# A change to a kernel

A Trainium2 kernel in raw Bass. Each change is traced through the code before it is run; then its result is given, and at the end why.

## The inputs

From the reference program:

~~~python
kernel_name = 'mk_conv_seq_d4_conv_nchw256_r4_8ed606'
~~~

The reference program's inputs, by name, type and shape:

~~~text
x: float32 [16, 64, 16, 16]
L0_conv_wq: float32 [64, 64]
L0_conv_bq: float32 [64]
L0_conv_wk: float32 [64, 64]
L0_conv_bk: float32 [64]
L0_conv_wv: float32 [64, 64]
L0_conv_bv: float32 [64]
L1_conv_w_off: float32 [27, 64, 3, 3]
L1_conv_b_off: float32 [27]
L1_conv_w_dcn: float32 [64, 64, 3, 3]
L1_conv_b_dcn: float32 [64]
L1_conv_gamma: float32 [64]
L1_conv_beta: float32 [64]
L1_conv_running_mean: float32 [64]
L1_conv_running_var: float32 [64]
L2_conv_wq: float32 [64, 64]
L2_conv_bq: float32 [64]
L2_conv_wk: float32 [64, 64]
L2_conv_bk: float32 [64]
L2_conv_wv: float32 [64, 64]
L2_conv_bv: float32 [64]
L2_conv_wp: float32 [64, 64]
L2_conv_bp: float32 [64]
L3_conv_ln1_w: float32 [64]
L3_conv_ln1_b: float32 [64]
L3_conv_dw_w: float32 [3, 3, 1, 64]
L3_conv_dw_b: float32 [64]
L3_conv_lr_dw_w: float32 [5, 1, 64]
L3_conv_lr_dw_b: float32 [64]
L3_conv_lr_g_w: float32 [64, 64]
L3_conv_lr_g_b: float32 [64]
L3_conv_rl_dw_w: float32 [5, 1, 64]
L3_conv_rl_dw_b: float32 [64]
L3_conv_rl_g_w: float32 [64, 64]
L3_conv_rl_g_b: float32 [64]
L3_conv_tb_dw_w: float32 [5, 1, 64]
L3_conv_tb_dw_b: float32 [64]
L3_conv_tb_g_w: float32 [64, 64]
L3_conv_tb_g_b: float32 [64]
L3_conv_bt_dw_w: float32 [5, 1, 64]
L3_conv_bt_dw_b: float32 [64]
L3_conv_bt_g_w: float32 [64, 64]
L3_conv_bt_g_b: float32 [64]
L3_conv_fuse_w: float32 [64, 64]
L3_conv_fuse_b: float32 [64]
L3_conv_ln2_w: float32 [64]
L3_conv_ln2_b: float32 [64]
L3_conv_ff1_w: float32 [256, 64]
L3_conv_ff1_b: float32 [256]
L3_conv_ff2_w: float32 [64, 128]
L3_conv_ff2_b: float32 [64]
~~~

## The kernel

This version passes the check below. Parts that the changes do not touch are left out, as marked.

~~~python
from contextlib import ExitStack
import numpy as np
import concourse.bass as bass
from concourse import mybir
F32 = mybir.dt.float32
F16 = mybir.dt.float16
ALU = mybir.AluOpType
ACT = mybir.ActivationFunctionType
AX_X = mybir.AxisListType.X
IMAGES, C, H, W = 16, 64, 16, 16
PIX = H * W
PAIRS = IMAGES // 2
P = 128
HALVES = PIX // P
HALF_ROWS = H // HALVES
TAPS = 9
AXES = 2 * TAPS
# ... lines 18 to 22 left out
PW = W + 2
SW = W + 4
UNIT = float(2 ** 12)
BN_EPS, LN_EPS = 1e-5, 1e-6
QK_SCALE = float(C) ** -0.5
# ... lines 28 to 34 stand in the diff
AT, PACK = {}, 0
# ... lines 36 to 51 stand in the diff
        def sb(name, shape, dt=F32):
            return ctx.enter_context(nc.sbuf_tensor("sb_" + name, shape, dt))
        def bank(name):
            return ctx.enter_context(nc.psum_tensor("ps_" + name, [P, 512], F32))
        def sem(name):
# ... lines 57 to 65 stand in the diff
        ff1_bh = sb("ff1_bh", [P, 1])
        x_in = sb("x_in", [P, PIX])
        qk_sb = sb("qk", [P, HALVES, 2, 2, C])
# ... lines 69 to 75 left out
        mix = sb("mix", [P, P])
        mix_b = sb("mix_b", [P, 1])
        x1 = sb("x1", [P, PIX])
        x1_pad = sb("x1_pad", [P, H + 2, PW])
        off = sb("off", [P, P])
# ... lines 81 to 83 left out
        hat = sb("hat", [P, 4, AXES, H])
# ... lines 85 to 88 left out
        wt = [[sb(f"wt{i}{h}", [P, 2 * PIX]) for h in range(HALVES)] for i in range(2)]
        smp = [sb(f"smp{i}", [P, PIX]) for i in range(2)]
        x2 = sb("x2", [P, PIX])
        q2 = sb("q2", [P, PIX])
        k2 = sb("k2", [P, PIX])
        v2 = sb("v2", [P, HALVES, P])
        b_max = [sb(f"b_max{b}", [P, HALVES]) for b in range(2)]
        b_neg = [sb(f"b_neg{b}", [P, HALVES]) for b in range(2)]
        b_sum = [sb(f"b_sum{b}", [P, HALVES]) for b in range(2)]
        b_rec = [sb(f"b_rec{b}", [P, HALVES]) for b in range(2)]
# ... lines 99 to 108 stand in the diff
        prod = [sb(f"prod{d}", [P, PIX]) for d in range(SCANS)]
        g_tmp = [sb(f"g_tmp{i}", [P, PIX]) for i in range(2)]
# ... lines 111 to 119 left out
        def part(name, rows=P):
            a, b = AT[name]
            return par_sb[0:rows, a:b]
        def col(name, i=0):
            a = AT[name][0] + i
            return par_sb[:, a:a + 1]
        def image(ap):
            return ap.rearrange("p (h w) -> p h w", h=H)
        yb = [bank(f"yb{h}") for h in range(HALVES)]
        xb = bank("xb")
        sm = [bank(f"sm{i}") for i in range(2)]
        cv = bank("cv")
# ... lines 132 to 140 stand in the diff
            if name not in S:
                S[name] = sem(name)
            return S[name]
        names_a = ["qk_mm", "qk_ok", "attn_mm", "a_max_ok", "a_neg_ok", "a_exp_ok", "a_rec_ok", "a_nrm_ok",
                   "at_mm", "at_ok", "mix_mm", "mix_ok", "x1_mm", "x1_ok", "x1_pad_ok", "off_mm", "off_ok",
                   "pos_mm", "pos_ok", "tanh_ok", "msk_ok", "dist_ok", "abs_ok", "hat_ok", "hat_y_ok",
# ... lines 147 to 154 stand in the diff
        names_b += [f"{e}{b}" for b in range(2) for e in ("logit_mm", "max_ok", "neg_ok", "exp_ok", "rec_ok",
                                                         "nrm_ok", "et_mm", "et_ok")]
        names_c = ["fuse_mm", "x4_ok", "st2_ok", "mv2_ok", "var2_ok", "rstd2_ok", "g2_ok", "h2_ok", "z2_ok",
                   "ff_mm0", "ff_mm1", "ff_act0", "ff_act1", "ff_u0", "ff_u1", "out_mm", "y_out_ok"]
        for name in names_a + names_m + names_b + names_c:
            ev(name)
        def tap(n, k):
            return n * TAPS - TAPS + (k + 1)
        def slot(n, s):
# ... lines 164 to 174 stand in the diff
            iteration(2, True, True, True, False)
            iteration(3, True, True, True, True)
            with eng.Fori(4, PAIRS) as n:
# ... lines 178 to 181 left out
        def walk(eng, steps_a, steps_b, steps_c, main, n, do_a, do_m, do_b, do_c, last_a):
# ... lines 183 to 200 left out
            if do_m:
                main(n, SLOTS)
# ... lines 203 to 214 stand in the diff
                sp.dma_start(out[n - 1, :, :], y_out[:, :]).then_inc(stored, 16)
            for n in range(1, 4):
                load(n)
            with sp.Fori(4, PAIRS) as n:
# ... lines 219 to 222 left out
            sp.wait_ge(stored, 16 * PAIRS)
        @block.tensor
# ... lines 225 to 230 stand in the diff
                for h in range(HALVES):
                    mm = nc.tensor.matmul(ma[:, 2 * P * h:2 * P * (h + 1)], x_in[:, P * h:P * (h + 1)],
                                          part("qk_w"), start=True, stop=True)
                mm.then_inc(ev("qk_mm"), 1)
            def attn(n):
                pe.wait_ge(ev("qk_ok"), n)
                for h in range(HALVES):
                    for b in range(2):
                        mm = nc.tensor.matmul(ma[C * b:C * (b + 1), 0:C], qk_sb[:, h, b, 0, :], qk_sb[:, h, b, 1, :],
                                              start=(h == 0), stop=(h == HALVES - 1))
                mm.then_inc(ev("attn_mm"), 1)
            def attn_t(n):
                settle(pe)
# ... lines 244 to 249 stand in the diff
                nc.tensor.matmul(ma[:, P:P + 1], at_sb[:, :], par_sb[0:C, b - 1:b], start=True, stop=True)\
                    .then_inc(ev("mix_mm"), 1)
            def x1_step(n):
                pe.wait_ge(ev("mix_ok"), n)
# ... lines 254 to 260 stand in the diff
                        r = t // 3 + HALF_ROWS * h
                        mm = nc.tensor.matmul(ma[C * h:C * (h + 1), 0:P],
                                              par_sb[:, a + 2 * OM * t:a + 2 * OM * (t + 1)],
                                              x1_pad[:, r:r + HALF_ROWS, t % 3:t % 3 + W],
                                              start=(t == 0), stop=(t == TAPS - 1))
                mm.then_inc(ev("off_mm"), 1)
            def off_t(n):
                pe.wait_ge(ev("off_ok"), n)
                nc.tensor.transpose(ma[:, 0:P], off[:, :], ident).then_inc(ev("pos_mm"), 1)
# ... lines 270 to 275 stand in the diff
                    else:
                        pe.wait_ge(ev(f"hats_ok{index - 1}"), n)
                    for g in range(g0, g1):
                        for b in range(2):
                            for h in range(HALVES):
                                at = 2 * PIX * (g - g0) + PIX * b + P * h
                                mm = nc.tensor.transpose(ma16[:, at:at + P], parts[:, 2 * h + b, 4 * g:4 * g + 4, :, :],
                                                         ident16)
                    mm.then_inc(ev(f"tr_mm{index}"), 1)
                return step
            def x1_t(n):
                pe.wait_ge(ev("hats_ok2"), n)
                pe.wait_ge(ev("x1_ok"), n)
                for h in range(HALVES):
                    mm = nc.tensor.transpose(ma[:, P * h:P * (h + 1)], x1[:, P * h:P * (h + 1)], ident)
                mm.then_inc(ev("x1t_mm"), 1)
            def spread(n, s):
                k, h = divmod(s, 2)
                g, odd = divmod(k, 2)
                if h == 0:
                    if k % 4 == 0:
                        pe.wait_ge(ev(f"hats_ok{k // 4}"), n)
                    wait_past(pe, ev("xe_ok"), tap(n, k - 1))
                    nc.tensor.matmul(xb[:, :], sel_sb[:, P * (1 + odd):P * (2 + odd)], hats[:, g, :],
                                     start=True, stop=True).then_inc(ev("xb_mm"), 1)
                wait_past(pe, ev("wt_ok"), slot(n, s - 2))
                nc.tensor.matmul(yb[h][:, :], sel_sb[:, P * (3 + 2 * odd + h):P * (4 + 2 * odd + h)], hats[:, g, :],
                                 start=True, stop=True).then_inc(ev("yb_mm"), 1)
# ... lines 304 to 309 stand in the diff
                                 start=(k == 0), stop=(k == TAPS - 1)).then_inc(ev("conv_mm"), 1)
            def main(n, s):
                if s == SLOTS:
                    conv(n, TAPS - 1)
# ... lines 314 to 322 left out
                for b in range(2):
                    mm = nc.tensor.matmul(sm[k % 2][C * b:C * (b + 1), 0:PIX], x1t[:, h, C * b:C * (b + 1)],
                                          wt[k % 2][h][:, PIX * b:PIX * (b + 1)], start=(h == 0), stop=(h == HALVES - 1))
                if h == 1:
                    mm.then_inc(ev("smp_mm"), 1)
                if h == 1 and k >= 1:
# ... lines 329 to 350 stand in the diff
                    mm.then_inc(ev(f"logit_mm{b}"), 1)
                return step
# ... lines 353 to 363 stand in the diff
                                                     b_nrm[b][:, h, P * j:P * (j + 1)], ident)
                    mm.then_inc(ev(f"et_mm{b}"), 1)
# ... lines 366 to 395 stand in the diff
                                              y_pad[:, 2:2 + H, 2:2 + W], start=True, stop=True)
                    mm.then_inc(ev(f"gate_mm{i}"), 1)
# ... lines 398 to 412 stand in the diff
                                              par_sb[C * b:C * (b + 1), a + HID * j:a + HID * (j + 1)],
                                              z2[C * b:C * (b + 1), :], start=True, stop=True)
# ... lines 415 to 421 stand in the diff
                    mm = nc.tensor.matmul(mb[C * b:C * (b + 1), 0:PIX], ff2_h[:, :], ff_u[b][:, :],
                                          start=True, stop=True)
                mm.then_inc(ev("out_mm"), 1)
# ... lines 425 to 444 stand in the diff
            def attn(n):
                act.wait_ge(ev("a_neg_ok"), n)
                nc.scalar.activation(a_exp[:, :], ma[:, 0:C], ACT.Exp, bias=a_neg[:, 0:1], scale=QK_SCALE,
                                     accum_out=a_sum[:, 0:1]).then_inc(ev("a_exp_ok"), 1)
            def attn_t(n):
# ... lines 450 to 461 stand in the diff
            def off_t(n):
                act.wait_ge(ev("pos_ok"), n)
                nc.scalar.activation(msk[:, :, :], ma[:, 0:4 * OM].rearrange("p (g m) -> p g m", m=OM)[:, :, AXES:AXES + TAPS],
                                     ACT.Tanh, scale=0.5).then_inc(ev("tanh_ok"), 1)
            def hat_step(n):
# ... lines 467 to 469 left out
            def split(n):
# ... lines 471 to 474 left out
            def tr(g0, g1, index):
                def step(n):
                    act.wait_ge(ev(f"tr_mm{index}"), n)
                    k = 2 * PIX * (g1 - g0)
                    nc.scalar.activation(hats[:, g0:g1, :].rearrange("p g q -> p (g q)"), ma16[:, 0:k], ACT.Copy)\
                        .then_inc(ev(f"hats_ok{index}"), 1)
# ... lines 481 to 489 left out
            def columns(n, k):
                act.wait_ge(ev("xb_mm"), tap(n, k))
                wait_past(act, ev("wt_ok"), slot(n, 2 * k - 3))
                nc.scalar.activation(xe[k % 2][:, :], xb[:, :], ACT.Copy).then_inc(ev("xe_ok"), 1)
# ... lines 494 to 499 stand in the diff
                    return
# ... lines 501 to 505 left out
            def qk2(n):
                act.wait_ge(ev("qk2_mm"), n)
                nc.scalar.activation(q2[:, :], mb[:, 0:PIX], ACT.Identity, bias=col("q_b"))
                nc.scalar.activation(k2[:, :], mb[:, PIX:2 * PIX], ACT.Identity, bias=col("k_b"))\
                    .then_inc(ev("qk2_ok"), 1)
            def soft(b):
                def step(n):
                    act.wait_ge(ev(f"neg_ok{b}"), n)
                    for h in range(HALVES):
                        last = nc.scalar.activation(b_exp[b][:, h, :], mb[:, PIX * h:PIX * (h + 1)], ACT.Exp,
                                                    bias=b_neg[b][:, h:h + 1], scale=QK_SCALE,
                                                    accum_out=b_sum[b][:, h:h + 1])
                    last.then_inc(ev(f"exp_ok{b}"), 1)
                return step
            def e_transpose(b):
                def step(n):
                    act.wait_ge(ev(f"et_mm{b}"), n)
# ... lines 523 to 535 stand in the diff
                    for j in range(2):
                        d = 2 * i + j
                        last = nc.scalar.activation(gates[:, d, :], mb[:, PIX * j:PIX * (j + 1)], ACT.Tanh,
                                                    bias=gate_bh[:, d:d + 1], scale=0.5)
                    last.then_inc(ev(f"gate_ok{i}"), 1)
                return step
            def ff(b):
                def step(n, nb):
                    act.wait_ge(ev(f"ff_mm{b}"), n)
                    nc.scalar.activation(ff_a[b][:, :], mb[:, 0:PIX], ACT.Identity, bias=col("ff1_b", 0))
                    nc.scalar.activation(ff_g[b][:, :], mb[:, PIX:2 * PIX], ACT.Tanh, bias=ff1_bh[:, 0:1], scale=0.5)\
                        .then_inc(ev(f"ff_act{b}"), 1)
                return step
# ... lines 549 to 570 stand in the diff
            def qk(n):
                dve.wait_ge(ev("qk_mm"), n)
                nc.vector.tensor_tensor(qk_sb[:, :, :, :, :].rearrange("p h b k c -> p h (b k c)"),
                                        ma[:, :].rearrange("p (h c) -> p h c", h=HALVES),
                                        part("qk_b").unsqueeze(1).to_broadcast([P, HALVES, 2 * P]),
                                        ALU.add).then_inc(ev("qk_ok"), 1)
            def attn(n):
                dve.wait_ge(ev("attn_mm"), n)
                nc.vector.tensor_reduce(a_max[:, :], ma[:, 0:C], AX_X, ALU.max).then_inc(ev("a_max_ok"), 1)
# ... lines 580 to 582 left out
            def attn_norm(n):
# ... lines 584 to 586 left out
                nc.vector.tensor_scalar(a_nrm[:, :], a_exp[:, :], a_rec[:, 0:1], None, ALU.mult)\
                    .then_inc(ev("a_nrm_ok"), 1)
            def x1_step(n):
# ... lines 590 to 596 stand in the diff
                    in0=ma[:, 0:4 * OM].rearrange("p (g m) -> p g m", m=OM)[:, :, 0:AXES], scalar=UNIT,
                    in1=part("base").rearrange("p (g a) -> p g a", g=4), op0=ALU.mult, op1=ALU.add)\
                    .then_inc(ev("pos_ok"), 1)
            def hat_step(n):
                dve.wait_ge(ev("tanh_ok"), n)
                nc.vector.tensor_scalar(msk[:, :, :], msk[:, :, :], 1.0, None, ALU.add).then_inc(ev("msk_ok"), 1)
            def hat_y(n):
# ... lines 604 to 616 left out
            def weights(n, s):
                k, h = divmod(s, 2)
                dve.wait_ge(ev("yb_mm"), slot(n, s))
                if h == 0:
# ... lines 621 to 631 stand in the diff
                    nc.vector.tensor_reduce(b_max[b][:, :], mb[:, :].rearrange("p (h j) -> p h j", h=HALVES), AX_X,
                                            ALU.max).then_inc(ev(f"max_ok{b}"), 1)
                    dve.wait_ge(ev(f"max_ok{b}"), n)
                    nc.vector.tensor_scalar(b_neg[b][:, :], b_max[b][:, :], -QK_SCALE, None, ALU.mult)\
                        .then_inc(ev(f"neg_ok{b}"), 1)
                return step
            def soft(b):
                def step(n):
                    dve.wait_ge(ev(f"exp_ok{b}"), n)
                    nc.vector.reciprocal(b_rec[b][:, :], b_sum[b][:, :]).then_inc(ev(f"rec_ok{b}"), 1)
                    dve.wait_ge(ev(f"rec_ok{b}"), n)
                    for h in range(HALVES):
                        last = nc.vector.tensor_scalar(b_nrm[b][:, h, :], b_exp[b][:, h, :], b_rec[b][:, h:h + 1], None,
                                                       ALU.mult)
                    last.then_inc(ev(f"nrm_ok{b}"), 1)
                return step
            def stats(src, st, mv, n, st_ok, mv_ok):
                nc.vector.bn_stats(st[:, :], src[:, :]).then_inc(ev(st_ok), 1)
                settle(dve)
                dve.wait_ge(ev(st_ok), n)
# ... lines 652 to 658 stand in the diff
            def ln1(n):
# ... lines 660 to 665 stand in the diff
                a = d * KS
                nc.vector.tensor_scalar(image(acc[d][0][:, :]), window(d, 0), col("scan_w", a), col("scan_b", d),
                                        ALU.mult, ALU.add).then_inc(ev(f"scan{d}"), 1)
                for j in range(1, KS):
                    dve.wait_ge(ev(f"scan{d}"), scan_count(n, j - 1))
                    nc.vector.scalar_tensor_tensor(out=image(acc[d][j % 2][:, :]), in0=window(d, j),
                                                   scalar=col("scan_w", a + j), in1=image(acc[d][(j - 1) % 2][:, :]),
                                                   op0=ALU.mult, op1=ALU.add).then_inc(ev(f"scan{d}"), 1)
# ... lines 674 to 679 left out
            def scan(d):
                def step(n, nb):
                    if d == 0:
                        dve.wait_ge(ev("y_ok"), n)
# ... lines 684 to 690 left out
            def fuse(n, nb):
                dve.wait_ge(ev("fuse_mm"), n)
                nc.vector.scalar_tensor_tensor(out=x4[:, :], in0=mb[:, 0:PIX], scalar=col("fuse_b"), in1=x3[:, :],
                                               op0=ALU.add, op1=ALU.add).then_inc(ev("x4_ok"), 1)
                dve.wait_ge(ev("x4_ok"), n)
                stats(x4, st2, mv2, n, "st2_ok", "mv2_ok")
            def ln2(n, nb):
# ... lines 698 to 700 left out
            def ff(b):
                def step(n, nb):
                    dve.wait_ge(ev(f"ff_act{b}"), n)
                    nc.vector.scalar_tensor_tensor(out=ff_u[b][:, :], in0=ff_g[b][:, :], scalar=1.0, in1=ff_a[b][:, :],
                                                   op0=ALU.add, op1=ALU.mult).then_inc(ev(f"ff_u{b}"), 1)
                return step
            def ff2(n, nb):
                dve.wait_ge(ev("out_mm"), n)
                dve.wait_ge(stored, 16 * n - 16)
                nc.vector.scalar_tensor_tensor(out=y_out[:, :], in0=mb[:, 0:PIX], scalar=col("ff2_b"), in1=x4[:, :],
# ... lines 711 to 721 stand in the diff
            nc.vector.memset(mix[:, :], 0.0).then_inc(zero_ok, 1)
# ... lines 723 to 739 stand in the diff
                    .then_inc(ev("dist_ok"), 1)
            def split(n):
                pool.wait_ge(ev("high_ok"), n)
                nc.gpsimd.tensor_tensor(parts[:, :, 0:AXES, 1, :], hat[:, :, :, :], parts[:, :, 0:AXES, 0, :],
                                        ALU.subtract).then_inc(ev("low_ok"), 1)
            def norm(src_mv, scl, gain, mv_ok, var_ok, rstd_ok, g_ok, h_ok):
                def step(n, *_):
# ... lines 747 to 751 left out
                    nc.gpsimd.tensor_tensor(scl[:, 1:2], scl[:, 0:1], half[:, :], ALU.pow).then_inc(ev(rstd_ok), 1)
                    pool.wait_ge(ev(rstd_ok), n)
                    nc.gpsimd.tensor_tensor(scl[:, 2:3], scl[:, 1:2], col(gain, 0), ALU.mult).then_inc(ev(g_ok), 1)
                    settle(pool)
                    pool.wait_ge(ev(g_ok), n)
                    nc.gpsimd.tensor_scalar(scl[:, 3:4], src_mv[:, 0:1], scl[:, 2:3], col(gain, 1), ALU.mult,
                                            ALU.subtract).then_inc(ev(h_ok), 1)
                return step
            def scan3(n, nb):
                d = 3
                settle(pool)
                pool.wait_ge(ev("y_ok"), n)
                a = d * KS
                nc.gpsimd.tensor_scalar(image(acc[d][0][:, :]), y_pad[:, 0:H, 2:2 + W], col("scan_w", a),
                                        col("scan_b", d), ALU.mult, ALU.add).then_inc(ev(f"scan{d}"), 1)
                for j in range(1, KS):
                    nc.gpsimd.tensor_scalar(image(g_tmp[j % 2][:, :]), y_pad[:, j:j + H, 2:2 + W], col("scan_w", a + j),
                                            0.0, ALU.mult, ALU.add).then_inc(ev("term"), 1)
# ... lines 770 to 773 left out
            def scan_end(n, nb):
                pool.wait_ge(ev("prod1"), n)
                nc.gpsimd.tensor_tensor(o_a[:, :], prod[0][:, :], prod[1][:, :], ALU.add).then_inc(ev("o_a"), 1)
                pool.wait_ge(ev("prod3"), n)
                nc.gpsimd.tensor_tensor(o_b[:, :], prod[2][:, :], prod[3][:, :], ALU.add).then_inc(ev("o_b"), 1)
# ... lines 779 to 808 stand in the diff
    wt = lambda w: np.ascontiguousarray(w.T)
    def twice(m):
        k, n = m.shape
        out = np.zeros((2, k, 2, n), f)
        out[0, :, 0], out[1, :, 1] = m, m
        return out.reshape(2 * k, 2 * n)
# ... lines 815 to 817 left out
    def spread(v):
        return np.broadcast_to(np.asarray(v).reshape(1, -1), (P, np.asarray(v).size))
# ... lines 820 to 833 left out
    d["iota"] = spread(np.arange(H, dtype=f) * f(UNIT))
    w = a["L1_conv_w_dcn"].reshape(C, C, TAPS).transpose(2, 1, 0)
    d["dcn_w"] = np.concatenate([twice(w[t]) for t in range(TAPS)], 1)
# ... lines 837 to 845 stand in the diff
    d["dw_b"] = both(a["L3_conv_dw_b"])
    taps = [a[f"L3_conv_{n}_dw_w"].reshape(KS, C)[::r] for n, r in (("lr", 1), ("rl", -1), ("tb", 1), ("bt", -1))]
    d["scan_w"] = both(np.concatenate(taps, 0).T)
# ... lines 849 to 859 left out
    return np.ascontiguousarray(np.concatenate([np.asarray(d[n], f).reshape(P, k) for n, k in PARTS], 1))
# ... lines 861 to 886 left out
~~~

## The check

Each version is built for the chip and then run in the instruction-level simulator with its race detector on. The run must end, and the outputs must be finite and agree with the reference within bounds. A version can fail by a data race, a semaphore race, a deadlock, NaN or inf, wrong values, a read of memory that it has not written, or a refusal by the build. The simulator fills memory that was never written with NaN and refuses most reads of bytes that still belong to an earlier tile.

## Change 1, to the kernel above

~~~diff
--- before.py
+++ after.py
@@ -28,7 +28,7 @@
 PARTS = [
     ("ident", P), ("qk_w", 2 * P), ("qk_b", 2 * P), ("av_w", P + 1), ("off_w", TAPS * 2 * OM), ("off_b", 1),
     ("base", 4 * AXES), ("iota", H), ("dcn_w", TAPS * P), ("bn", 5), ("q_w", P), ("k_w", P), ("v_w", P),
-    ("p_w", P), ("v_b", P), ("q_b", 1), ("k_b", 1), ("p_b", 1), ("ln1", 2), ("dw_w", TAPS), ("dw_b", 1),
+    ("p_w", P), ("v_b", 1), ("q_b", 1), ("k_b", 1), ("p_b", 1), ("ln1", 2), ("dw_w", TAPS), ("dw_b", 1),
     ("scan_w", SCANS * KS), ("scan_b", SCANS), ("gate_w", SCANS * P), ("gate_b", SCANS), ("fuse_w", P),
     ("fuse_b", 1), ("ln2", 2), ("ff1_w", 2 * HID), ("ff1_b", 2), ("ff2_w", C), ("ff2_b", 1),
 ]
@@ -36,16 +36,17 @@
 for _name, _n in PARTS:
     AT[_name] = (PACK, PACK + _n)
     PACK += _n
+FIRST = AT["av_w"][0]
 EARLY = AT["dcn_w"][0]
 SLOTS = 2 * TAPS
-PLAN_A = {1: ["qk"], 2: ["attn"], 3: ["attn_norm"], 4: ["attn_t"], 5: ["mix"], 6: ["x1"], 8: ["off"],
-          9: ["off_t"], 10: ["hat"], 12: ["abs"], 13: ["hat_y"], 14: ["split"], 15: ["tr0"], 16: ["tr1"],
+PLAN_A = {0: ["qk"], 1: ["attn"], 2: ["attn_norm"], 3: ["attn_t"], 4: ["mix"], 5: ["x1"], 7: ["off"],
+          8: ["off_t"], 9: ["hat"], 11: ["abs"], 12: ["hat_y"], 13: ["split"], 15: ["tr0"], 16: ["tr1"],
           17: ["tr2"]}
 PLAN_B = {1: ["qk2"], 2: ["v2"], 3: ["logit0"], 4: ["soft0"], 5: ["logit1", "nrm0"], 6: ["soft1"],
-          7: ["et0", "nrm1"], 8: ["et1"], 9: ["av"], 11: ["x3"], 13: ["ln1"], 15: ["dw"], 16: ["gate0"],
-          17: ["gate1"]}
+          7: ["et0", "nrm1"], 8: ["et1"], 10: ["av", "x3"], 11: ["ln1"], 12: ["dw"], 15: ["gate0"],
+          16: ["gate1"]}
 PLAN_C = {0: ["scan3", "scan0"], 1: ["scan1"], 2: ["scan2"], 3: ["gated"], 4: ["scan_end"], 6: ["fuse"],
-          7: ["ln2"], 10: ["ff0"], 11: ["u0"], 12: ["ff1"], 13: ["u1"], 14: ["ff2"]}
+          7: ["ln2"], 9: ["ff0"], 10: ["u0"], 12: ["ff1"], 13: ["u1"], 14: ["ff2"]}
 def program(nc, x, par, sel, out):
     ctx = ExitStack()
     with ctx:
@@ -57,9 +58,10 @@
             return ctx.enter_context(nc.semaphore(name))
         par_sb = sb("par", [P, PACK])
         sel_sb = sb("sel", [P, 7 * P], F16)
-        diag = sb("diag", [P, TAPS, P])
         half = sb("half", [P, 1])
         bn_s = sb("bn_s", [P, 5])
+        pv_w = sb("pv_w", [P, P])
+        pv_b = sb("pv_b", [P, 1])
         fuse_h = sb("fuse_h", [P, P])
         ff2_h = sb("ff2_h", [P, C])
         gate_bh = sb("gate_bh", [P, SCANS])
@@ -99,10 +101,10 @@
         b_exp = [sb(f"b_exp{b}", [P, HALVES, PIX]) for b in range(2)]
         b_nrm = [sb(f"b_nrm{b}", [P, HALVES, PIX]) for b in range(2)]
         e_t = [sb(f"e_t{b}", [P, HALVES, PIX]) for b in range(2)]
-        att2 = sb("att2", [P, PIX])
         x3 = sb("x3", [P, PIX])
         st1, mv1, sc1 = sb("st1", [P, 6]), sb("mv1", [P, 2]), sb("sc1", [P, 4])
         z_pad = sb("z_pad", [P, H + 2, PW])
+        dw_acc = [sb(f"dw_acc{i}", [P, PIX]) for i in range(2)]
         y_pad = sb("y_pad", [P, H + 4, SW])
         gates = sb("gates", [P, SCANS, PIX])
         acc = [[sb(f"acc{d}{i}", [P, PIX]) for i in range(2)] for d in range(SCANS)]
@@ -132,9 +134,9 @@
         ma = bank("ma")
         mb = bank("mb")
         ma16 = ma[:, :].bitcast(F16)
-        par_in, par_late, sel_in = sem("par_in"), sem("par_late"), sem("sel_in")
-        diag_ok, zero_ok, half_ok = sem("diag_ok"), sem("zero_ok"), sem("half_ok")
-        prep_act, bn_step = sem("prep_act"), sem("bn_step")
+        par_first, par_in, par_late, sel_in = sem("par_first"), sem("par_in"), sem("par_late"), sem("sel_in")
+        zero_ok, half_ok = sem("zero_ok"), sem("half_ok")
+        prep_mm, prep_act, bn_step = sem("prep_mm"), sem("prep_act"), sem("bn_step")
         x_loaded, stored = sem("x_loaded"), sem("stored")
         S = {}
         def ev(name):
@@ -147,8 +149,8 @@
                    "high_ok", "low_ok", "tr_mm0", "tr_mm1", "tr_mm2", "hats_ok0", "hats_ok1", "hats_ok2",
                    "x1t_mm", "x1t_ok"]
         names_m = ["xb_mm", "xe_ok", "smp_mm", "smp_ok", "conv_mm", "yb_mm", "wt_ok", "x2_ok"]
-        names_b = ["qk2_mm", "qk2_ok", "v2_mm", "v2_ok", "av_mm", "av_ok", "x3_mm", "x3_ok", "st1_ok", "mv1_ok",
-                   "var1_ok", "rstd1_ok", "g1_ok", "h1_ok", "z_ok", "dw_mm", "y_ok", "gate_mm0", "gate_mm1",
+        names_b = ["qk2_mm", "qk2_ok", "v2_mm", "v2_ok", "x3_mm", "x3_ok", "st1_ok", "mv1_ok",
+                   "var1_ok", "rstd1_ok", "g1_ok", "h1_ok", "z_ok", "dw_step", "y_ok", "gate_mm0", "gate_mm1",
                    "gate_ok0", "gate_ok1", "o_a", "o_b", "o_ok"]
         names_b += [f"scan{d}" for d in range(SCANS)]
         names_b += [f"prod{d}" for d in range(SCANS)] + ["term"]
@@ -164,11 +166,16 @@
             return n * SLOTS - SLOTS + (s + 1)
         def scan_count(n, j):
             return n * KS - KS + (j + 1)
+        def dw_count(n, t):
+            return n * (TAPS - 1) - (TAPS - 1) + (t + 1)
         def wait_past(eng, semaphore, value):
             if not isinstance(value, int) or value > 0:
                 eng.wait_ge(semaphore, value)
+        def once(eng, n, first, semaphore, count):
+            if isinstance(n, int) and n == first:
+                eng.wait_ge(semaphore, count)
         def settle(eng):
-            eng.wait_ge(par_in, 16)
+            eng.wait_ge(par_first, 16)
         def schedule(eng, iteration):
             iteration(0, True, False, False, False)
             iteration(1, True, True, False, False)
@@ -203,12 +210,13 @@
         block = ctx.enter_context(nc.Block())
         @block.sync
         def _(sp):
-            sp.dma_start(par_sb[:, 0:EARLY], par[:, 0:EARLY]).then_inc(par_in, 16)
+            sp.dma_start(par_sb[:, 0:FIRST], par[:, 0:FIRST]).then_inc(par_first, 16)
             sp.dma_start(x_in[:, :], x[0, :, :]).then_inc(x_loaded, 16)
+            sp.dma_start(par_sb[:, FIRST:EARLY], par[:, FIRST:EARLY]).then_inc(par_in, 16)
             sp.dma_start(sel_sb[:, :], sel[:, :]).then_inc(sel_in, 16)
             sp.dma_start(par_sb[:, EARLY:PACK], par[:, EARLY:PACK]).then_inc(par_late, 16)
             def load(n):
-                sp.wait_ge(ev("x1_ok"), n)
+                sp.wait_ge(ev("x1_pad_ok"), n)
                 sp.dma_start(x_in[:, :], x[n, :, :]).then_inc(x_loaded, 16)
             def store(n):
                 sp.wait_ge(ev("y_out_ok"), n)
@@ -225,6 +233,25 @@
         def _(pe):
             ident = part("ident")
             ident16 = sel_sb[:, 0:P]
+            def bank_mb(step, n, nb=None):
+                RELEASE = {"qk2": "qk2_ok", "v2": "v2_ok", "logit0": "exp_ok0", "logit1": "exp_ok1", "et0": "et_ok0",
+                           "et1": "et_ok1", "av": "x3_ok", "gate0": "gate_ok0", "gate1": "gate_ok1", "fuse": "x4_ok",
+                           "ff0": "ff_act0", "ff1": "ff_act1", "ff2": "y_out_ok"}
+                order = []
+                for t in range(SLOTS):
+                    order += [("C", q) for q in PLAN_C.get(t, ()) if q in RELEASE]
+                    order += [("B", q) for q in PLAN_B.get(t, ()) if q in RELEASE]
+                i = [q for _, q in order].index(step)
+                me, (prev, what) = order[i][0], order[i - 1]
+                wrapped = 1 if i == 0 else 0
+                if me == "B":
+                    v = n - wrapped if prev == "B" else n - 1 - wrapped
+                else:
+                    if prev == "C":
+                        v = n - wrapped
+                    else:
+                        v = nb if not wrapped else n
+                wait_past(pe, ev(RELEASE[what]), v)
             def qk(n):
                 pe.wait_ge(x_loaded, 16 * n)
                 pe.wait_ge(ev("x1t_ok"), n - 1)
@@ -244,6 +271,7 @@
                 pe.wait_ge(ev("a_nrm_ok"), n)
                 nc.tensor.transpose(ma[0:C, 0:P], a_nrm[:, :], ident).then_inc(ev("at_mm"), 1)
             def mix_step(n):
+                once(pe, n, 1, par_in, 16)
                 pe.wait_ge(ev("at_ok"), n)
                 a, b = AT["av_w"]
                 nc.tensor.matmul(ma[:, 0:P], par_sb[0:C, a:b - 1], at_sb[:, :], start=True, stop=True)
@@ -254,7 +282,6 @@
                 nc.tensor.matmul(ma[:, 0:PIX], mix[:, :], x_in[:, :], start=True, stop=True).then_inc(ev("x1_mm"), 1)
             def off_step(n):
                 pe.wait_ge(ev("x1_pad_ok"), n)
-                pe.wait_ge(ev("x1_ok"), n)
                 a = AT["off_w"][0]
                 for t in range(TAPS):
                     for h in range(HALVES):
@@ -270,6 +297,7 @@
             def tr(g0, g1, index):
                 def step(n):
                     if index == 0:
+                        once(pe, n, 1, sel_in, 16)
                         pe.wait_ge(ev("high_ok"), n)
                         pe.wait_ge(ev("low_ok"), n)
                         pe.wait_ge(ev("tanh_ok"), n)
@@ -304,6 +332,7 @@
             def conv(n, k):
                 pe.wait_ge(ev("smp_ok"), tap(n, k))
                 if k == 0:
+                    once(pe, n, 1, par_late, 16)
                     pe.wait_ge(ev("x2_ok"), n - 1)
                 a = AT["dcn_w"][0] + P * k
                 nc.tensor.matmul(cv[:, 0:PIX], par_sb[:, a:a + P], smp[k % 2][:, :],
@@ -329,22 +358,21 @@
                     conv(n, k - 1)
             def qk2(n):
                 pe.wait_ge(ev("x2_ok"), n)
-                pe.wait_ge(ev("gate_ok1"), n - 1)
+                bank_mb("qk2", n)
                 nc.tensor.matmul(mb[:, 0:PIX], part("q_w"), x2[:, :], start=True, stop=True)
                 nc.tensor.matmul(mb[:, PIX:2 * PIX], part("k_w"), x2[:, :], start=True, stop=True)\
                     .then_inc(ev("qk2_mm"), 1)
             def v2_step(n):
-                pe.wait_ge(ev("qk2_ok"), n)
+                bank_mb("v2", n)
                 for h in range(HALVES):
-                    mm = nc.tensor.matmul(mb[:, P * h:P * (h + 1)], x2[:, P * h:P * (h + 1)], part("v_w"),
+                    mm = nc.tensor.matmul(mb[:, P * h:P * (h + 1)], x2[:, P * h:P * (h + 1)], pv_w[:, :],
                                           start=True, stop=True)
                 mm.then_inc(ev("v2_mm"), 1)
             def logit(b):
                 def step(n):
                     if b == 0:
-                        pe.wait_ge(ev("v2_ok"), n)
-                    else:
-                        pe.wait_ge(ev("exp_ok0"), n)
+                        pe.wait_ge(ev("qk2_ok"), n)
+                    bank_mb(f"logit{b}", n)
                     for h in range(HALVES):
                         mm = nc.tensor.matmul(mb[:, PIX * h:PIX * (h + 1)], q2[C * b:C * (b + 1), P * h:P * (h + 1)],
                                               k2[C * b:C * (b + 1), :], start=True, stop=True)
@@ -353,11 +381,7 @@
             def e_transpose(b):
                 def step(n):
                     pe.wait_ge(ev(f"nrm_ok{b}"), n)
-                    if b == 0:
-                        pe.wait_ge(ev("exp_ok1"), n)
-                        pe.wait_ge(ev("x4_ok"), n - 1)
-                    else:
-                        pe.wait_ge(ev("et_ok0"), n)
+                    bank_mb(f"et{b}", n)
                     for j in range(HALVES):
                         for h in range(HALVES):
                             mm = nc.tensor.transpose(mb[:, PIX * j + P * h:PIX * j + P * (h + 1)],
@@ -366,30 +390,18 @@
                 return step
             def av(n):
                 pe.wait_ge(ev("et_ok1"), n)
+                pe.wait_ge(ev("v2_ok"), n)
+                bank_mb("av", n)
                 for j in range(HALVES):
                     for b in range(2):
                         mm = nc.tensor.matmul(mb[C * b:C * (b + 1), 0:PIX], v2[:, j, C * b:C * (b + 1)],
                                               e_t[b][:, j, :], start=(j == 0), stop=(j == HALVES - 1))
-                mm.then_inc(ev("av_mm"), 1)
-            def x3_step(n):
-                pe.wait_ge(ev("av_ok"), n)
-                pe.wait_ge(ev("ff_act0"), n - 1)
-                nc.tensor.matmul(mb[:, 0:PIX], part("p_w"), att2[:, :], start=True, stop=True)\
-                    .then_inc(ev("x3_mm"), 1)
-            def dw(n):
-                pe.wait_ge(ev("z_ok"), n)
-                pe.wait_ge(ev("x3_ok"), n)
-                pe.wait_ge(ev("y_out_ok"), n - 1)
-                for t in range(TAPS):
-                    mm = nc.tensor.matmul(mb[:, 0:PIX], diag[:, t, :], z_pad[:, t // 3:t // 3 + H, t % 3:t % 3 + W],
-                                          start=(t == 0), stop=(t == TAPS - 1))
-                mm.then_inc(ev("dw_mm"), 1)
+                mm.then_inc(ev("x3_mm"), 1)
             def gate(i):
                 def step(n):
                     if i == 0:
                         pe.wait_ge(ev("y_ok"), n)
-                    else:
-                        pe.wait_ge(ev("gate_ok0"), n)
+                    bank_mb(f"gate{i}", n)
                     for j in range(2):
                         a = AT["gate_w"][0] + P * (2 * i + j)
                         mm = nc.tensor.matmul(mb[:, PIX * j:PIX * (j + 1)], par_sb[:, a:a + P],
@@ -398,15 +410,13 @@
                 return step
             def fuse(n, nb):
                 pe.wait_ge(ev("o_ok"), n)
-                pe.wait_ge(ev("exp_ok1"), nb)
+                bank_mb("fuse", n, nb)
                 nc.tensor.matmul(mb[:, 0:PIX], fuse_h[:, :], o_sum[:, :], start=True, stop=True)\
                     .then_inc(ev("fuse_mm"), 1)
             def ff(b):
                 def step(n, nb):
                     pe.wait_ge(ev("z2_ok"), n)
-                    pe.wait_ge(ev("av_ok" if b == 0 else "x3_ok"), nb)
-                    if b == 1:
-                        pe.wait_ge(ev("ff_act0"), n)
+                    bank_mb(f"ff{b}", n, nb)
                     a = AT["ff1_w"][0]
                     for j in range(2):
                         mm = nc.tensor.matmul(mb[:, PIX * j:PIX * (j + 1)],
@@ -415,7 +425,7 @@
                     mm.then_inc(ev(f"ff_mm{b}"), 1)
                 return step
             def ff2(n, nb):
-                pe.wait_ge(ev("ff_act1"), n)
+                bank_mb("ff2", n, nb)
                 pe.wait_ge(ev("ff_u0"), n)
                 pe.wait_ge(ev("ff_u1"), n)
                 for b in range(2):
@@ -425,20 +435,23 @@
             steps_a = {"qk": qk, "attn": attn, "attn_t": attn_t, "mix": mix_step, "x1": x1_step, "off": off_step,
                        "off_t": off_t, "tr0": tr(0, 2, 0), "tr1": tr(2, 4, 1), "tr2": tr(4, 5, 2)}
             steps_b = {"qk2": qk2, "v2": v2_step, "logit0": logit(0), "logit1": logit(1), "et0": e_transpose(0),
-                       "et1": e_transpose(1), "av": av, "x3": x3_step, "dw": dw, "gate0": gate(0),
+                       "et1": e_transpose(1), "av": av, "gate0": gate(0),
                        "gate1": gate(1)}
             steps_c = {"fuse": fuse, "ff0": ff(0), "ff1": ff(1), "ff2": ff2}
             def last_a(n):
                 x1_t(n)
                 spread(n, 0)
                 spread(n, 1)
+            def prepare():
+                pe.wait_ge(par_late, 16)
+                nc.tensor.matmul(mb[:, 0:P], part("v_w"), part("p_w"), start=True, stop=True)
+                nc.tensor.matmul(mb[:, P:P + 1], part("p_w"), col("v_b"), start=True, stop=True).then_inc(prep_mm, 1)
             def iteration(n, do_a, do_m, do_b, do_c):
+                if isinstance(n, int) and n == 1:
+                    prepare()
+                once(pe, n, 2, prep_act, 6)
                 walk(pe, steps_a, steps_b, steps_c, main, n, do_a, do_m, do_b, do_c, last_a)
-            pe.wait_ge(par_in, 16)
-            pe.wait_ge(sel_in, 16)
-            pe.wait_ge(par_late, 16)
-            pe.wait_ge(diag_ok, TAPS)
-            pe.wait_ge(prep_act, 4)
+            pe.wait_ge(par_first, 16)
             schedule(pe, iteration)
         @block.scalar
         def _(act):
@@ -450,12 +463,14 @@
                 act.wait_ge(ev("at_mm"), n)
                 nc.scalar.activation(at_sb[:, :], ma[0:C, 0:P], ACT.Copy).then_inc(ev("at_ok"), 1)
             def mix_step(n):
+                once(act, n, 1, zero_ok, 5)
                 act.wait_ge(ev("mix_mm"), n)
                 for b in range(2):
                     r = slice(C * b, C * (b + 1))
                     nc.scalar.activation(mix[r, r], ma[r, r], ACT.Copy)
                 nc.scalar.activation(mix_b[:, :], ma[:, P:P + 1], ACT.Copy).then_inc(ev("mix_ok"), 1)
             def off_step(n):
+                once(act, n, 1, par_in, 16)
                 act.wait_ge(ev("off_mm"), n)
                 nc.scalar.activation(off[:, :], ma[:, 0:P], ACT.Identity, bias=col("off_b"))\
                     .then_inc(ev("off_ok"), 1)
@@ -494,6 +509,7 @@
             def main(n, s):
                 if s == SLOTS:
                     samples(n, TAPS - 1)
+                    once(act, n, 1, bn_step, 5)
                     act.wait_ge(ev("conv_mm"), tap(n, TAPS - 1))
                     nc.scalar.activation(x2[:, :], cv[:, 0:PIX], ACT.Relu, bias=bn_s[:, 3:4], scale=bn_s[:, 2:3])\
                         .then_inc(ev("x2_ok"), 1)
@@ -523,13 +539,10 @@
                     nc.scalar.activation(e_t[b][:, :, :].rearrange("p j i -> p (j i)"), mb[:, :], ACT.Copy)\
                         .then_inc(ev(f"et_ok{b}"), 1)
                 return step
-            def av(n):
-                act.wait_ge(ev("av_mm"), n)
-                nc.scalar.activation(att2[:, :], mb[:, 0:PIX], ACT.Copy).then_inc(ev("av_ok"), 1)
-            def dw(n):
-                act.wait_ge(ev("dw_mm"), n)
-                nc.scalar.activation(y_pad[:, 2:2 + H, 2:2 + W], image(mb[:, 0:PIX]), ACT.Identity,
-                                     bias=col("dw_b")).then_inc(ev("y_ok"), 1)
+            def v2_step(n):
+                act.wait_ge(ev("v2_mm"), n)
+                nc.scalar.activation(v2[:, :, :].rearrange("p h c -> p (h c)"), mb[:, 0:PIX], ACT.Copy)\
+                    .then_inc(ev("v2_ok"), 1)
             def gate(i):
                 def step(n):
                     act.wait_ge(ev(f"gate_mm{i}"), n)
@@ -549,22 +562,25 @@
             steps_a = {"attn": attn, "attn_t": attn_t, "mix": mix_step, "off": off_step, "off_t": off_t,
                        "abs": hat_step, "split": split, "tr0": tr(0, 2, 0), "tr1": tr(2, 4, 1), "tr2": tr(4, 5, 2)}
             steps_b = {"qk2": qk2, "soft0": soft(0), "soft1": soft(1), "et0": e_transpose(0), "et1": e_transpose(1),
-                       "av": av, "dw": dw, "gate0": gate(0), "gate1": gate(1)}
+                       "v2": v2_step, "gate0": gate(0), "gate1": gate(1)}
             steps_c = {"ff0": ff(0), "ff1": ff(1)}
+            def prepare():
+                act.wait_ge(par_late, 16)
+                nc.scalar.mul(fuse_h[:, :], part("fuse_w"), 0.5).then_inc(prep_act, 1)
+                nc.scalar.mul(ff2_h[:, :], part("ff2_w"), 0.5).then_inc(prep_act, 1)
+                nc.scalar.mul(gate_bh[:, :], part("gate_b"), 0.5).then_inc(prep_act, 1)
+                nc.scalar.mul(ff1_bh[:, :], col("ff1_b", 1), 0.5).then_inc(prep_act, 1)
+                act.wait_ge(prep_mm, 1)
+                nc.scalar.activation(pv_w[:, :], mb[:, 0:P], ACT.Copy).then_inc(prep_act, 1)
+                nc.scalar.activation(pv_b[:, :], mb[:, P:P + 1], ACT.Identity, bias=col("p_b")).then_inc(prep_act, 1)
             def iteration(n, do_a, do_m, do_b, do_c):
+                if isinstance(n, int) and n == 1:
+                    prepare()
+                once(act, n, 2, prep_act, 6)
                 walk(act, steps_a, steps_b, steps_c, main, n, do_a, do_m, do_b, do_c, last_a)
             def last_a(n):
                 x1_t(n)
                 columns(n, 0)
-            act.wait_ge(par_late, 16)
-            nc.scalar.mul(fuse_h[:, :], part("fuse_w"), 0.5).then_inc(prep_act, 1)
-            nc.scalar.mul(ff2_h[:, :], part("ff2_w"), 0.5).then_inc(prep_act, 1)
-            nc.scalar.mul(gate_bh[:, :], part("gate_b"), 0.5).then_inc(prep_act, 1)
-            nc.scalar.mul(ff1_bh[:, :], col("ff1_b", 1), 0.5).then_inc(prep_act, 1)
-            act.wait_ge(prep_act, 4)
-            act.wait_ge(par_in, 16)
-            act.wait_ge(bn_step, 5)
-            act.wait_ge(zero_ok, 4)
             schedule(act, iteration)
         @block.vector
         def _(dve):
@@ -590,7 +606,11 @@
                 dve.wait_ge(ev("x1_mm"), n)
                 nc.vector.scalar_tensor_tensor(out=x1[:, :], in0=ma[:, 0:PIX], scalar=mix_b[:, 0:1], in1=x_in[:, :],
                                                op0=ALU.add, op1=ALU.add).then_inc(ev("x1_ok"), 1)
+                nc.vector.scalar_tensor_tensor(out=x1_pad[:, 1:1 + H, 1:1 + W], in0=image(ma[:, 0:PIX]),
+                                               scalar=mix_b[:, 0:1], in1=image(x_in[:, :]),
+                                               op0=ALU.add, op1=ALU.add).then_inc(ev("x1_pad_ok"), 1)
             def off_t(n):
+                once(dve, n, 1, par_in, 16)
                 dve.wait_ge(ev("pos_mm"), n)
                 nc.vector.scalar_tensor_tensor(
                     out=pos[:, :].rearrange("p (g a) -> p g a", g=4),
@@ -621,11 +641,6 @@
                     dve.wait_ge(ev("xe_ok"), tap(n, k))
                 nc.vector.tensor_tensor(wt[k % 2][h][:, :], yb[h][:, :], xe[k % 2][:, :], ALU.mult)\
                     .then_inc(ev("wt_ok"), 1)
-            def v2_step(n):
-                dve.wait_ge(ev("v2_mm"), n)
-                nc.vector.tensor_tensor(v2[:, :, :], mb[:, 0:PIX].rearrange("p (h c) -> p h c", h=HALVES),
-                                        part("v_b").unsqueeze(1).to_broadcast([P, HALVES, P]), ALU.add)\
-                    .then_inc(ev("v2_ok"), 1)
             def logit(b):
                 def step(n):
                     dve.wait_ge(ev(f"logit_mm{b}"), n)
@@ -652,7 +667,7 @@
                 nc.vector.bn_aggr(mv[:, :], st[:, :]).then_inc(ev(mv_ok), 1)
             def x3_step(n):
                 dve.wait_ge(ev("x3_mm"), n)
-                nc.vector.scalar_tensor_tensor(out=x3[:, :], in0=mb[:, 0:PIX], scalar=col("p_b"), in1=x2[:, :],
+                nc.vector.scalar_tensor_tensor(out=x3[:, :], in0=mb[:, 0:PIX], scalar=pv_b[:, 0:1], in1=x2[:, :],
                                                op0=ALU.add, op1=ALU.add).then_inc(ev("x3_ok"), 1)
                 dve.wait_ge(ev("x3_ok"), n)
                 stats(x3, st1, mv1, n, "st1_ok", "mv1_ok")
@@ -660,6 +675,17 @@
                 dve.wait_ge(ev("h1_ok"), n)
                 nc.vector.tensor_scalar(z_pad[:, 1:1 + H, 1:1 + W], image(x3[:, :]), sc1[:, 2:3], sc1[:, 3:4],
                                         ALU.mult, ALU.subtract).then_inc(ev("z_ok"), 1)
+            def dw(n):
+                src = lambda t: z_pad[:, t // 3:t // 3 + H, t % 3:t % 3 + W]
+                dve.wait_ge(ev("z_ok"), n)
+                nc.vector.tensor_scalar(image(dw_acc[0][:, :]), src(0), col("dw_w", 0), col("dw_b"), ALU.mult, ALU.add)\
+                    .then_inc(ev("dw_step"), 1)
+                for t in range(1, TAPS):
+                    dve.wait_ge(ev("dw_step"), dw_count(n, t - 1))
+                    to = image(dw_acc[t % 2][:, :]) if t < TAPS - 1 else y_pad[:, 2:2 + H, 2:2 + W]
+                    nc.vector.scalar_tensor_tensor(out=to, in0=src(t), scalar=col("dw_w", t),
+                                                   in1=image(dw_acc[(t - 1) % 2][:, :]), op0=ALU.mult, op1=ALU.add)\
+                        .then_inc(ev("dw_step" if t < TAPS - 1 else "y_ok"), 1)
             def window(d, j):
                 return y_pad[:, 2:2 + H, j:j + W] if d < 2 else y_pad[:, j:j + H, 2:2 + W]
             def scan_conv(n, d, base):
@@ -711,11 +737,13 @@
                                                op0=ALU.add, op1=ALU.add).then_inc(ev("y_out_ok"), 1)
             steps_a = {"qk": qk, "attn": attn, "attn_norm": attn_norm, "x1": x1_step, "off_t": off_t,
                        "hat": hat_step, "hat_y": hat_y}
-            steps_b = {"v2": v2_step, "logit0": logit(0), "logit1": logit(1), "nrm0": soft(0), "nrm1": soft(1),
-                       "x3": x3_step, "ln1": ln1}
+            steps_b = {"logit0": logit(0), "logit1": logit(1), "nrm0": soft(0), "nrm1": soft(1),
+                       "x3": x3_step, "ln1": ln1, "dw": dw}
             steps_c = {"scan0": scan(0), "scan1": scan(1), "scan2": scan(2), "gated": gated_all, "fuse": fuse,
                        "ln2": ln2, "u0": ff(0), "u1": ff(1), "ff2": ff2}
             def iteration(n, do_a, do_m, do_b, do_c):
+                once(dve, n, 2, par_late, 16)
+                once(dve, n, 2, prep_act, 6)
                 walk(dve, steps_a, steps_b, steps_c, main, n, do_a, do_m, do_b, do_c, last_a)
             def last_a(n):
                 weights(n, 0)
@@ -723,17 +751,14 @@
             nc.vector.memset(z_pad[:, :, :], 0.0).then_inc(zero_ok, 1)
             nc.vector.memset(y_pad[:, :, :], 0.0).then_inc(zero_ok, 1)
             nc.vector.memset(parts[:, :, AXES:4 * GROUPS, :, :], 0.0).then_inc(zero_ok, 1)
-            dve.wait_ge(zero_ok, 4)
-            dve.wait_ge(par_in, 16)
-            dve.wait_ge(par_late, 16)
+            nc.vector.memset(x1_pad[:, :, :], 0.0).then_inc(zero_ok, 1)
+            dve.wait_ge(zero_ok, 5)
+            dve.wait_ge(par_first, 16)
             schedule(dve, iteration)
         @block.gpsimd
         def _(pool):
-            def x1_step(n):
-                settle(pool)
-                pool.wait_ge(ev("x1_ok"), n)
-                nc.gpsimd.tensor_copy(x1_pad[:, 1:1 + H, 1:1 + W], image(x1[:, :])).then_inc(ev("x1_pad_ok"), 1)
             def hat_step(n):
+                once(pool, n, 1, par_in, 16)
                 pool.wait_ge(ev("pos_ok"), n)
                 nc.gpsimd.tensor_tensor(dist[:, :, :], pos[:, :].unsqueeze(2).to_broadcast([P, 4 * AXES, H]),
                                         part("iota").unsqueeze(1).to_broadcast([P, 4 * AXES, H]), ALU.subtract)\
@@ -779,30 +804,29 @@
                 pool.wait_ge(ev("o_b"), n)
                 pool.wait_ge(ev("o_a"), n)
                 nc.gpsimd.tensor_tensor(o_sum[:, :], o_a[:, :], o_b[:, :], ALU.add).then_inc(ev("o_ok"), 1)
-            steps_a = {"x1": x1_step, "hat": hat_step, "split": split}
+            steps_a = {"hat": hat_step, "split": split}
             steps_b = {"x3": norm(mv1, sc1, "ln1", "mv1_ok", "var1_ok", "rstd1_ok", "g1_ok", "h1_ok")}
             steps_c = {"fuse": norm(mv2, sc2, "ln2", "mv2_ok", "var2_ok", "rstd2_ok", "g2_ok", "h2_ok"),
                        "scan3": scan3, "scan_end": scan_end}
+            def prepare():
+                pool.wait_ge(par_late, 16)
+                nc.gpsimd.tensor_scalar(bn_s[:, 0:1], col("bn", 1), BN_EPS, 1.0, ALU.add, ALU.mult)\
+                    .then_inc(bn_step, 1)
+                pool.wait_ge(bn_step, 1)
+                nc.gpsimd.tensor_tensor(bn_s[:, 1:2], bn_s[:, 0:1], half[:, :], ALU.pow).then_inc(bn_step, 1)
+                pool.wait_ge(bn_step, 2)
+                nc.gpsimd.tensor_tensor(bn_s[:, 2:3], bn_s[:, 1:2], col("bn", 0), ALU.mult).then_inc(bn_step, 1)
+                nc.gpsimd.tensor_tensor(bn_s[:, 4:5], col("bn", 4), col("bn", 2), ALU.subtract).then_inc(bn_step, 1)
+                pool.wait_ge(bn_step, 4)
+                nc.gpsimd.tensor_scalar(bn_s[:, 3:4], bn_s[:, 4:5], bn_s[:, 2:3], col("bn", 3), ALU.mult, ALU.add)\
+                    .then_inc(bn_step, 1)
             def iteration(n, do_a, do_m, do_b, do_c):
+                if isinstance(n, int) and n == 1:
+                    prepare()
                 walk(pool, steps_a, steps_b, steps_c, lambda n, s: None, n, do_a, do_m, do_b, do_c,
                      lambda n: None)
             nc.gpsimd.memset(half[:, :], -0.5).then_inc(half_ok, 1)
-            nc.gpsimd.memset(x1_pad[:, :, :], 0.0).then_inc(half_ok, 1)
-            pool.wait_ge(par_in, 16)
-            pool.wait_ge(par_late, 16)
-            pool.wait_ge(half_ok, 2)
-            nc.gpsimd.tensor_scalar(bn_s[:, 0:1], col("bn", 1), BN_EPS, 1.0, ALU.add, ALU.mult).then_inc(bn_step, 1)
-            pool.wait_ge(bn_step, 1)
-            nc.gpsimd.tensor_tensor(bn_s[:, 1:2], bn_s[:, 0:1], half[:, :], ALU.pow).then_inc(bn_step, 1)
-            pool.wait_ge(bn_step, 2)
-            nc.gpsimd.tensor_tensor(bn_s[:, 2:3], bn_s[:, 1:2], col("bn", 0), ALU.mult).then_inc(bn_step, 1)
-            nc.gpsimd.tensor_tensor(bn_s[:, 4:5], col("bn", 4), col("bn", 2), ALU.subtract).then_inc(bn_step, 1)
-            pool.wait_ge(bn_step, 4)
-            nc.gpsimd.tensor_scalar(bn_s[:, 3:4], bn_s[:, 4:5], bn_s[:, 2:3], col("bn", 3), ALU.mult, ALU.add)\
-                .then_inc(bn_step, 1)
-            for t in range(TAPS):
-                nc.gpsimd.tensor_scalar(diag[:, t, :], part("ident"), col("dw_w", t), 0.0, ALU.mult, ALU.add)\
-                    .then_inc(diag_ok, 1)
+            pool.wait_ge(half_ok, 1)
             schedule(pool, iteration)
 def _pack(a):
     f = np.float32
@@ -837,9 +861,9 @@
     d["bn"] = np.concatenate([both(a["L1_conv_" + n]) for n in
                               ("gamma", "running_var", "running_mean", "beta", "b_dcn")], 1)
     for n in "qkvp":
-        d[n + "_w"] = twice(wt(a["L2_conv_w" + n]))
+        w = a["L2_conv_w" + n]
+        d[n + "_w"] = twice(w if n == "v" else wt(w))
         d[n + "_b"] = both(a["L2_conv_b" + n])
-    d["v_b"] = spread(np.concatenate([a["L2_conv_bv"]] * 2))
     for n in ("1", "2"):
         d["ln" + n] = np.concatenate([both(a[f"L3_conv_ln{n}_w"]), both(a[f"L3_conv_ln{n}_b"])], 1)
     d["dw_w"] = both(a["L3_conv_dw_w"].reshape(TAPS, C).T)
~~~

### Trace

1. Hunks in order.
   - `PARTS`: `v_b` shrinks from P columns to 1.
   - `FIRST` is added and the plans are renumbered. `PLAN_B` loses its own `x3` slot, which joins `av` at 10; `dw` moves to 12.
   - Buffers: `diag` and `att2` go; `pv_w`, `pv_b`, `dw_acc` come.
   - Semaphores: `par_first`, `prep_mm`, `dw_step` come; `diag_ok`, `av_mm`, `av_ok`, `dw_mm` go. `dw_count` and `once` are new, and `settle` waits `par_first`.
   - SP: the parameter load is split into three, and `load` waits `x1_pad_ok`.
   - PE: `bank_mb`, late parameter waits, `prepare` into `mb`, `av` writing the x3 product directly; `x3` and `dw` go.
   - ACT: `v2` evacuation, `prepare`; `av` and `dw` go.
   - DVE: writes `x1_pad`, runs `dw`, uses `pv_b`, clears `x1_pad`.
   - Pool: loses `x1` and `diag`; the batch-norm preparation moves to iteration 1.
   - `_pack`: `v_w` untransposed, `v_b` through `both`.

2. Parameter arrival. The first DMA holds ident, qk_w, qk_b; the second av_w to iota; the third dcn_w onward. Each has its own semaphore, so no fill mixing arises.
   - PE first reads av_w in `mix_step`, after `once(pe, n, 1, par_in, 16)`; off_w follows in PE order.
   - ACT reads off_b after its `once` in `off_step`; DVE reads base after the one in `off_t`; Pool reads iota after the one in `hat_step`.
   - `ident16` is first read by `tr0`, after `sel_in`.
   - Stage A gets image 1 in iteration 0, as the start of `schedule` and the one-ahead loads suggest; the body of `walk` is left out.
   - Late columns: PE, ACT and Pool wait `par_late` in `prepare` at iteration 1. DVE waits at iteration 2, where stage B first runs. All readers are covered.

3. Does `prepare` deadlock? ACT waits `prep_mm` 1 at the head of iteration 1. PE issues those matmuls at the head of its iteration 1, having waited only `par_late`. PE's preceding `last_a` needs `hats_ok*` from ACT steps that precede ACT's `prepare`. ACT raises `prep_act` six times: four `mul`, `pv_w`, `pv_b`. PE, ACT and DVE wait 6 at iteration 2. There is no cycle.

4. Prepared values. Both matmuls use `start=True` in one bank, columns 0:128 and 128:129. The second clears the written bits of the bank but not the data, as the Trainium skill's PSUM page states, and nothing accumulates onto the first. For `pv_w`, `lhsT = v_w` is [out, in] from `twice(w)` and `rhs = p_w` is [in, out], giving sum over o of Wv[o,i]·Wp[p,o], indexed [i, p]. That is the product wanted. `pv_b` is Wp·bv + bp. Softmax rows sum to one, so a constant v bias passes through unchanged. `both` gives [P,1], matching `("v_b", 1)`.

5. `v2` and `av`. ACT copies 256 columns into `v2` viewed as [P, 256], and PE `av` waits `v2_ok`. The overwrite for the next pair follows `v2_mm`, which PE completes after the previous `av`. In `av`, b=0 writes partitions 0–63 and b=1 64–127, so the two accumulation groups lie in different quadrants and their `start` flags do not meet. DVE adds `pv_b`, covered by `prep_act` 6.

6. `bank_mb` by hand. The order is qk2(1), v2(2), logit0(3), logit1(5), fuse(C6), et0(7), et1(8), ff0(C9), av(10), ff1(C12), ff2(C14), gate0(15), gate1(16). No slot holds both a B and a C entry, so the unseen order inside a slot does not matter.
   - B waits: qk2 on gate_ok1 n−1; v2 on qk2_ok n; logit0 on v2_ok n; logit1 on exp_ok0 n; et0 on x4_ok n−1; et1 on et_ok0 n; av on ff_act0 n−1; gate0 on y_out_ok n−1; gate1 on gate_ok0 n.
   - C waits: fuse on exp_ok1 nb; ff0 on et_ok1 nb; ff1 on x3_ok nb; ff2 on ff_act1 n.
   - At n=1 the n−1 values are 0 and are skipped by `wait_past`; the prepare read of `mb` is then covered by `prep_act` 6.
   - The removed code used the same n−1 and nb relations (`x4_ok` n−1 in et0, `exp_ok1` nb in fuse). Every release comes from the last reader: for logits, DVE max leads to neg, which leads to ACT exp.

7. Slot deadlock. PE `av` at 10 needs ff_act0 (ACT 9), et_ok1 (ACT 8) and v2_ok (ACT 2). PE ff1 at 12 needs x3_ok from DVE 10. DVE `ln1` at 11 needs Pool `x3` at 10, whose queue holds `hat` at 9, fed by DVE `off_t` at 8. DVE `u1` at 13 follows ACT ff1 at 12, PE ff2 is at 14, and gate0 at 15 needs y_ok (DVE 12) and y_out_ok (DVE 14). Stage A runs off 7, off_t 8, hat 9, abs 11, hat_y 12, split 13, tr0 15. Each printed producer slot is no later than its consumer slot.

8. `x1_pad` on DVE. `in0` is one PSUM operand, `in1` SBUF, the scalar `mix_b`: legal. Could `ma` be overwritten while DVE reads it? PE `off_step` waits `x1_pad_ok`, raised by the second of two reads on a strict FIFO engine. `load` waits the same event before refilling `x_in`. The border is cleared by the DVE memset, followed by `dve.wait_ge(zero_ok, 5)`, and the memsets number five: mix, z_pad, y_pad, parts, x1_pad. Next-image writes follow `x1_mm`, which follows the earlier `off_mm` on PE.

9. `dw` on DVE. `dw_step` rises for t=0..7, eight times a pair. For n=1 the waits for t=1..8 are 1..8; for n=2, 9..16; for n=8, 57..64. t=8 reads `dw_acc[1]`, written by t=7, and raises `y_ok`. Each dependent instruction has a wait, which the Trainium skill's VectorE page requires for a same-engine read after a write. The scans wait `y_ok` in `scan(0)` before reading `y_pad`.

10. Could `dw` overwrite `y_pad` under readers of the previous pair? PE's gates precede `av` in PE order, and DVE has waited `x3_mm`. DVE's own scans are earlier in its queue, and its `fuse_mm` wait at slot 6, which follows prod3, covers them. Pool's scan3 feeds prod3, then o_b, `o_ok` and `fuse_mm`, which DVE waits at slot 6. Some lines inside scan3 and those that raise prod3 are left out, but the chain from prod3 on is printed. The old PE readers of `z_pad` are gone, so `ln1` and `dw` share one queue, and DVE waits `y_ok` in `scan(0)` before the next `ln1`.

11. Late waits. ACT reads `bn_s` after `once(act, n, 1, bn_step, 5)`, and Pool raises it five times in iteration 1. `half` is covered by `half_ok` 1. `x2` for the next pair is written after conv tap 8, whose `wt` inputs come later in the DVE queue than `x3`, which itself waits `x3_ok`. SBUF use falls, since `diag` alone was 4608 bytes per partition.

12. No fault is found. The riskiest new access is the `y_pad` write in `dw`, closed for the gates by `dve.wait_ge(ev("x3_mm"), n)` and for scan3 by the `fuse_mm` wait. The residual risk lies in the unseen `walk` and the simulator's view of transitive order. The forecast is a pass.

Verdict before the run: it passes the check (chance of passing: 86 in 100).

### Result

The version failed with a data race.

~~~text
PsumBankConflict: PSUM bank conflict (core 0): PE WRITE(ps_mb) and the earlier Activation READ(ps_mb) both use PSUM bank 7, partitions 0-31, and nothing orders them: the earlier instruction is Activation instruction #71 and engine PE is only synchronized with Activation instructions through #68.
Prior Instruction I-1642 : ACT Activation out=[dt.float32@sb_b_exp1_set+256:[[512, 128], [1, 256]], dt.float32@sb_b_sum1_set+1:[[2, 128], [1, 1]]] in=[dt.float32@ps_mb_set+256:[[512, 128], [1, 256]], dt.float32@sb_b_neg1_set+1:[[2, 128], [1, 1]], 0.125, 0] func=ActivationFunctionType.Exp  update:S[exp_ok1]++1
Current Instruction I-492 :  PE Matmult wait:S[nrm_ok0]>=1 out=[dt.float32@ps_mb_set:[[512, 128], [1, 128]]] in=[dt.float32@sb_par_set:[[4113, 128], [1, 128]], dt.float32@sb_b_nrm0_set:[[512, 128], [1, 128]]] start_tensor_calc=True stop_tensor_calc=True is_transpose=True tile_size=(128, 128) tile_position=(0, 0) 
~~~

## Trying a fix

The message sets PE's `et0` transpose into `ps_mb`, waiting only `nrm_ok0`, against Activation #71, the second Exp of `soft1` reading `mb`; PE is synchronized through #68. `nrm_ok0` follows `exp_ok0`, not `exp_ok1`. In `bank_mb`, `et0` follows `fuse`, so it waits `x4_ok` at n-1. For pair 1 that is 0 and is skipped; stage C is off in iteration 2, so no `fuse` waits `exp_ok1` either. The change removed the direct wait.

The same slip stands at the end: `ff1` waits `x3_ok` at nb, leaving `ff_act0` to `av`. With stage B off, no `av` runs, and ACT may still read `ff0`'s result. Each step needs its own stage's previous release; adding it at these two steps leaves `bank_mb`'s cross-stage waits whole.

~~~diff
--- before.py
+++ after.py
@@ -382,4 +382,6 @@
                 def step(n):
                     pe.wait_ge(ev(f"nrm_ok{b}"), n)
+                    if b == 0:
+                        pe.wait_ge(ev("exp_ok1"), n)
                     bank_mb(f"et{b}", n)
                     for j in range(HALVES):
@@ -417,4 +419,6 @@
                 def step(n, nb):
                     pe.wait_ge(ev("z2_ok"), n)
+                    if b == 1:
+                        pe.wait_ge(ev("ff_act0"), n)
                     bank_mb(f"ff{b}", n, nb)
                     a = AT["ff1_w"][0]
~~~

Pair 1's `et0` now follows both Exp reads, and the last pair's `ff1` follows both ACT reads of `ff0`'s result. The producers stand at earlier slots, 6 before 7 and 9 before 12, so no deadlock is expected. No count or buffer changes. The other switched-off neighbours are covered: `av` by `et_ok1`, `gate0` through `y_ok`, `ff0` through `z2_ok`. The risk left is `fuse` at the end, which likely rests on left-out gating lines, or another hidden fault. Chance of passing: 83 in 100.

The patched version passed the check.

The run confirms that the patched version passes the check; it was not run on a chip. It cures the reported race by restoring the removed `exp_ok1` wait. The `exp_ok1` wait is spare once `fuse` runs ahead of `et0`, so it adds no order there. The `ff_act0` hunk rests on how the left-out lines end the schedule and was not tested alone, so its fault is not proven.

## Why change 1 failed

The deciding rule, in the Trainium skill's PSUM page and applied by the check, is that two engines on one bank and quadrant must be ordered, even at disjoint columns.

Before the change, `et0` had its own wait for the last reader of `logit1`'s result, whether or not stage C ran.

On a chip the result could be wrong if the two overlap in time: the page reports collisions with wrong reads, and `et0` overwrites all 512 columns of `mb`, including logits that `soft1` may still be reading.

The trace in hindsight. Step 6 went wrong: "At n=1 the n−1 values are 0 and are skipped by `wait_past`; the prepare read of `mb` is then covered by `prep_act` 6." It asked only about the prepare read and never asked who held `mb` when the skipped predecessor did not run. It also noted that the removed code "used the same n−1 and nb relations". It left out that the removed `et0` had `pe.wait_ge(ev("exp_ok1"), n)` beside the `x4_ok` wait, and the minus lines show it going. Step 12 then found no fault and called the `y_pad` write the riskiest new access, while the fault stood in the printed `bank_mb`.

Step 6 also listed "ff1 on x3_ok nb" without asking about a trip with C and no B, though the minus lines show the `ff_act0` wait at n going as well. Such a trip is likely at the end of the schedule, whose lines are left out. The patched version waits there too, but no run showed that fault.

To carry over. When explicit bank-release waits are replaced by a rule derived from a merged steady-state order, trace the first and last pipeline trips, where a stage is absent, and find which step really held the bank before each one. Compare every removed wait with what the rule emits at n=1 and in the last trips.
